# A change to a kernel

A Trainium2 kernel in raw Bass. Each change is traced through the code before it is run; then its result is given, and at the end why.

## The inputs

From the reference program:

~~~python
kernel_name = 'mk_seq_postln_d1_jaxref_r4_1cc643'
_drawn_inputs = setup_inputs
def setup_inputs(seed: int=0):
    np.random.seed(seed)
    _w = jnp.asarray
    def _L0_attn_setup():
        import jax, jax.numpy as jnp
        import numpy as np
        B, T, C = (4, 512, 256)
        H = 16
        D = C // H
        key = jax.random.key(seed)
        k1, k2, k3, k4, k5 = jax.random.split(key, 5)
        s = 0.02
        return {'x': jax.random.normal(k1, (B, T, C), dtype=jnp.float32), 'Wqkv': jax.random.normal(k2, (C, 3 * C), dtype=jnp.float32) * s, 'bqkv': jnp.zeros((3 * C,), dtype=jnp.float32), 'Wout': jax.random.normal(k3, (C, C), dtype=jnp.float32) * s, 'bout': jnp.zeros((C,), dtype=jnp.float32)}
    _L0_attn_in = _L0_attn_setup()
    def _L0_ffn_setup():
        import jax, jax.numpy as jnp
        import numpy as np
        D_IN, D_HID = (256, 1024)
        def _ternary(key, shape):
            return jax.random.randint(key, shape, -1, 2).astype(jnp.float32)
        def _tlin(x, w, s):
            return jnp.einsum('bsi,oi->bso', x, w) * s
        key = jax.random.key(seed)
        ks = jax.random.split(key, 12)
        inv = lambda fan: 1.0 / np.sqrt(fan).astype(np.float32)
        return {'x': jax.random.normal(ks[0], (4, 512, D_IN), dtype=jnp.float32), 'w1_w': _ternary(ks[1], (D_HID, D_IN)), 'w1_s': jax.random.uniform(ks[2], (D_HID,), dtype=jnp.float32) * inv(D_IN), 'w2_w': _ternary(ks[3], (D_HID, D_IN)), 'w2_s': jax.random.uniform(ks[4], (D_HID,), dtype=jnp.float32) * inv(D_IN), 'h1_w': _ternary(ks[5], (D_HID, D_HID)), 'h1_s': jax.random.uniform(ks[6], (D_HID,), dtype=jnp.float32) * inv(D_HID), 'h2_w': _ternary(ks[7], (D_HID, D_HID)), 'h2_s': jax.random.uniform(ks[8], (D_HID,), dtype=jnp.float32) * inv(D_HID), 'w3_w': _ternary(ks[9], (D_IN, D_HID)), 'w3_s': jax.random.uniform(ks[10], (D_IN,), dtype=jnp.float32) * inv(D_HID)}
    _L0_ffn_in = _L0_ffn_setup()
    _d = {'L0_attn_x': _L0_attn_in['x'], 'L0_attn_Wqkv': _L0_attn_in['Wqkv'], 'L0_attn_bqkv': _L0_attn_in['bqkv'], 'L0_attn_Wout': _L0_attn_in['Wout'], 'L0_attn_bout': _L0_attn_in['bout'], 'L0_ffn_w1_w': _L0_ffn_in['w1_w'], 'L0_ffn_w1_s': _L0_ffn_in['w1_s'], 'L0_ffn_w2_w': _L0_ffn_in['w2_w'], 'L0_ffn_w2_s': _L0_ffn_in['w2_s'], 'L0_ffn_h1_w': _L0_ffn_in['h1_w'], 'L0_ffn_h1_s': _L0_ffn_in['h1_s'], 'L0_ffn_h2_w': _L0_ffn_in['h2_w'], 'L0_ffn_h2_s': _L0_ffn_in['h2_s'], 'L0_ffn_w3_w': _L0_ffn_in['w3_w'], 'L0_ffn_w3_s': _L0_ffn_in['w3_s']}
    _x0 = _d['L0_attn_x']
    _d['L0_attn_x'] = jax.random.normal(jax.random.fold_in(jax.random.key(seed), 1), (16, 512, 256), dtype=_x0.dtype)
    del _x0
    return _d
def setup_inputs(seed=0):
    import zlib
    import numpy as np
    out = dict(_drawn_inputs(seed))
    spreads = {'L0_attn_bqkv': (0.0, 0.1), 'L0_attn_bout': (0.0, 0.1)}
    factors = {'L0_attn_Wqkv': 4.786,
     'L0_ffn_w1_w': 8.0,
     'L0_ffn_w1_s': 8.0,
     'L0_ffn_w2_w': 8.0,
     'L0_ffn_w2_s': 8.0,
     'L0_ffn_h1_w': 8.0,
     'L0_ffn_h1_s': 8.0,
     'L0_ffn_h2_w': 8.0,
     'L0_ffn_h2_s': 8.0,
     'L0_ffn_w3_w': 8.0,
     'L0_ffn_w3_s': 8.0}
    for name, (base, spread) in spreads.items():
        noise = np.random.default_rng([zlib.crc32(name.encode()), seed]).standard_normal(out[name].shape)
        drawn = base * np.exp(spread * noise) if base else spread * noise
        out[name] = jnp.asarray(drawn.astype(out[name].dtype))
    for name, factor in factors.items():
        out[name] = (out[name] * factor).astype(out[name].dtype)
    return out
~~~

## The kernel

This version passes the check below. Parts that the changes do not touch are left out, as marked.

~~~python
from contextlib import ExitStack
import numpy as np
import concourse.bass as bass
from concourse import mybir
F32 = mybir.dt.float32
F32R = mybir.dt.float32r
BF16 = mybir.dt.bfloat16
I32 = mybir.dt.int32
ACT = mybir.ActivationFunctionType
ALU = mybir.AluOpType
AX_X = mybir.AxisListType.X
P = 128
B, T, C = 16, 512, 256
H = 16
D = C // H
HID = 1024
SCALE = float(D) ** -0.5
EPS = 1e-5
NEG = -3.0e38
PIECE = 2048
LOW_BITS = 0xFFF
CB = C // P
KB = HID // P
TB = T // P
HALF = T // 2
G = 4
NG = H // G
PAIRS = G // 2
PARTS = 4
SROWS = PARTS * D
NM_ROWS = 2 * G
VW = D + 1
EXP_UNITS = [0, 4, 8, 10, 11]
MISC = 3
ORDER = """
# ... lines 36 to 79 left out
HEAD_ORDER = """
table:0:Exp:0 qk:0:0 raw:0:0 raw:0:1 raw:0:2 raw:0:3 raw:0:4 raw:0:5 columns:0 qk:0:1 raw:0:6 raw:0:7 raw:0:8
raw:0:9 raw:0:10 stack:0:0
max:0:0:3:0 max:0:0:3:1 v:0:0 max:0:0:3:2 max:0:0:3:3 v:0:1 max:0:0:2:0 max:0:0:2:1 stack:0:1 qk:0:2
max:0:0:2:2 max:0:0:2:3 max:0:0:1:0 max:0:0:1:1 v:0:2 max:0:0:1:2 max:0:0:1:3 max:0:0:0:0 max:0:0:0:1 v:0:3
max:0:0:0:2 max:0:0:0:3 neg_split:0:0 neg_max:0:0 qk:0:3 load_xT:1 weights:0:0 weights:0:1
exp:0:0:0 max:0:1:3:0 max:0:1:3:1 exp:0:0:1 max:0:1:3:2 max:0:1:3:3 exp:0:0:2 max:0:1:2:0 max:0:1:2:1
exp:0:0:3 max:0:1:2:2 max:0:1:2:3 exp:0:0:4 max:0:1:1:0 max:0:1:1:1 exp:0:0:5 max:0:1:1:2 bias:0 exp:0:0:6
max:0:1:1:3 exp:0:0:7 max:0:1:0:0 pv:0:0:0 exp:0:0:8 max:0:1:0:1 exp:0:0:9 max:0:1:0:2 pv:0:0:1 exp:0:0:10
max:0:1:0:3 neg_split:0:1 pv:0:0:2 pv:0:0:3 neg_max:0:1 stack:0:2 o_out:0:0 load_x:0 weights:0:2 weights:0:3
exp:0:1:0 max:0:2:3:0 max:0:2:3:1 exp:0:1:1 max:0:2:3:2 max:0:2:3:3 exp:0:1:2 max:0:2:2:0 max:0:2:2:1
exp:0:1:3 max:0:2:2:2 max:0:2:2:3 exp:0:1:4 max:0:2:1:0 max:0:2:1:1 exp:0:1:5 max:0:2:1:2 qk:1:0 exp:0:1:6
max:0:2:1:3 exp:0:1:7 max:0:2:0:0 pv:0:1:0 exp:0:1:8 max:0:2:0:1 exp:0:1:9 max:0:2:0:2 pv:0:1:1 exp:0:1:10
max:0:2:0:3 neg_split:0:2 pv:0:1:2 pv:0:1:3 neg_max:0:2 stack:0:3 o_out:0:1 weights:0:4 weights:0:5
exp:0:2:0 max:0:3:3:0 max:0:3:3:1 exp:0:2:1 max:0:3:3:2 max:0:3:3:3 exp:0:2:2 max:0:3:2:0 max:0:3:2:1
exp:0:2:3 max:0:3:2:2 max:0:3:2:3 exp:0:2:4 max:0:3:1:0 max:0:3:1:1 exp:0:2:5 max:0:3:1:2 qk:1:1 exp:0:2:6
max:0:3:1:3 exp:0:2:7 max:0:3:0:0 pv:0:2:0 exp:0:2:8 max:0:3:0:1 exp:0:2:9 max:0:3:0:2 pv:0:2:1 exp:0:2:10
max:0:3:0:3 neg_split:0:3 pv:0:2:2 pv:0:2:3 neg_max:0:3 stack:1:0 o_out:0:2 weights:0:6 weights:0:7
exp:0:3:0 max:1:0:3:0 max:1:0:3:1 exp:0:3:1 max:1:0:3:2 max:1:0:3:3 exp:0:3:2 max:1:0:2:0 max:1:0:2:1
exp:0:3:3 max:1:0:2:2 max:1:0:2:3 exp:0:3:4 max:1:0:1:0 max:1:0:1:1 exp:0:3:5 max:1:0:1:2 exp:0:3:6
max:1:0:1:3 exp:0:3:7 max:1:0:0:0 pv:0:3:0 exp:0:3:8 max:1:0:0:1 weight_test:0:0 weight_test:0:1 exp:0:3:9
max:1:0:0:2 pv:0:3:1 exp:0:3:10 max:1:0:0:3 neg_split:1:0 pv:0:3:2 pv:0:3:3 neg_max:1:0 o_out:0:3 den:0
stack:1:1 qk:1:2
weights:0:8 weights:0:9 weights:0:10 v:1:0 v:1:1 weight_test:0:2 weight_test:0:3 weight_test:0:4 rec_save:0
rec_load:0 v:1:2 v:1:3 den_turn:0 weight_test:0:5 weight_test:0:6 weight_test:0:7 weight_test:0:8
weight_test:0:9 weight_test:0:10 low_bits:0
"""
def plan(order):
    def value(word):
        return int(word) if word.lstrip("-").isdigit() else word
    steps = [[value(w) for w in entry.split(":")] for entry in order.split()]
    return [(s[0], s[1], tuple(s[2:])) for s in steps]
STEPS = plan(ORDER)
HEAD = plan(HEAD_ORDER)
PARTED = {"h1": 2, "h2": 2, "ffn_out": 1, "y": 1}
def bank_of(kind, off, args):
    return (kind, off, args[:PARTED[kind]]) if kind in PARTED else (kind, off, args)
def ring_banks(plan_steps):
    at, banks = 0, {}
    for kind, off, args in plan_steps:
        if kind == "den_turn":
            keys = [(kind, off, (m,)) for m in range(CB)]
        elif kind in ("qk", "v", "gu", "x1_turn", "neg_max", "bias", "weight_flag") or kind in PARTED:
# ... lines 123 to 130 left out
BANKS = ring_banks(STEPS)
BANKS["weight_flag", 0, ()] = BANKS["gu", -1, (0, 0)]
HEAD_BANKS = ring_banks(HEAD)
def qk_before(half):
    first = next(n for n, s in enumerate(STEPS) if s[0] == "gu" and s[2][0] == half)
    return sum(s[0] == "qk" for s in STEPS[:first]) - sum(s[0] == "qk" and s[1] == 0 for s in STEPS)
def gated_before(g):
    at = next(n for n, s in enumerate(STEPS) if s[0] == "qk" and s[2] == (g,))
    return sum(s[0] == "ffn_hi" for s in STEPS[:at])
def steps_of(i):
    if i == 0:
        return HEAD
    steps = [s for s in STEPS if i is None or 0 <= i + s[1] < B]
    if i == 1:
        steps.insert(next(n for n, s in enumerate(steps) if s[0] == "gu"), ("weight_flag", 0, ()))
    return steps
def banks_of(steps):
    return HEAD_BANKS if steps is HEAD else BANKS
def over(nc, base, name, shape, dt):
    return nc.alloc_sbuf_tensor_at(name, shape, dt, offset=base)
def build(nc, x, xT, w_qk, w_v, w_out, w_ffn, cols_in, b_out, s3, out):
    with ExitStack() as ctx:
        def sb(name, shape, dt=F32):
            return ctx.enter_context(nc.sbuf_tensor(name, shape, dt))
        def psum(name, shape):
            return ctx.enter_context(nc.psum_tensor(name, shape, F32))
        def sem(name):
            return ctx.enter_context(nc.semaphore(name))
        def dram(name, shape):
            return nc.dram_tensor(name, shape, F32, kind="Internal").ap()
# ... lines 161 to 165 left out
        FFN = (W1, W2, H1, H2, W3)
# ... lines 167 to 169 left out
        Qs = sb("Qs", [P, 2, PAIRS, 2, T], F32R)
        Ks = sb("Ks", [P, 2, PAIRS, T], F32R)
        Vo = sb("Vo", [P, TB, H, VW])
        o_at = nc.sbuf_base
        Osb = sb("Osb", [P, T])
# ... lines 175 to 182 left out
        Xlo = sb("Xlo", [P, KB, HALF], F32R)
        Yhi = sb("Yhi", [P, KB, HALF], F32R)
        Ylo = sb("Ylo", [P, KB, HALF], F32R)
        x1Thi = sb("x1Thi", [P, CB, T], F32R)
        x1Tlo = sb("x1Tlo", [P, CB, T], F32R)
        full_h = sb("full_h", [P, HALF])
        xz = sb("xz", [P, 2, TB, C])
# ... lines 190 to 192 left out
        c_hi = sb("c_hi", [P, T], F32R)
        full_g = over(nc, c_at, "full_g", [P, 2, HALF], F32)
        c_lo = sb("c_lo", [P, T], F32R)
# ... lines 196 to 204 left out
        bqk_c, bv_c = cols[:, 0:NG], cols[:, 4:6]
# ... lines 206 to 216 left out
        pM = psum("pM", [P, 2, T])
        pO = psum("pO", [P, T])
        ring = psum("ring", [P, MISC, T])
        raw = [dram(f"raw{n}", w.shape) for n, w in enumerate(w_ffn)]
        qk_d = dram("qk_d", [NG, P, PARTS, T])
# ... lines 222 to 227 left out
        const_rows, osb_set, pads = sem("const_rows"), sem("osb_set"), sem("pads")
        qk_saved, nm_in, o_moved = map(sem, ("qk_saved", "nm_in", "o_moved"))
        stack_in = [sem("stack_in0"), sem("stack_in1")]
        den_in, rec_saved, rec_in, stored = map(sem, ("den_in", "rec_saved", "rec_in", "stored"))
        qk_ready, v_ready, e_ready, m_ready, pv_done = map(sem, ("qk_ready", "v_ready", "e_ready", "m_ready", "pv_done"))
# ... lines 233 to 235 left out
        o_out, nm_done, x1_hi, v_copied = map(sem, ("o_out", "nm_done", "x1_hi", "v_copied"))
        qk_lo, m_done, m_split, gated, ffn_full, h_lo = map(sem, ("qk_lo", "m_done", "m_split", "gated", "ffn_full", "h_lo"))
        x1_lo, rc_done, o_norm, ln1, ln2 = map(sem, ("x1_lo", "rc_done", "o_norm", "ln1", "ln2"))
        mask_done, x_lo, xr_ready, ln1_pow, ln2_pow = map(sem, ("mask_done", "x_lo", "xr_ready", "ln1_pow", "ln2_pow"))
        consts, zeroed, cols_set, tested, passed = map(sem, ("consts", "zeroed", "cols_set", "tested", "passed"))
# ... lines 241 to 243 left out
        TABLES = sum(kind == "table" for kind, _, _ in STEPS)
        HEAD_TABLES = sum(kind == "table" for kind, _, _ in HEAD)
        SAVES = 16 * 5
        N_CONSTS = 10
        def need(eng, s, n):
            if not (isinstance(n, int) and n <= 0):
                eng.wait_ge(s, n)
        def held(eng):
            eng.sem_inc(passed, 1)
        def pipeline(eng, body):
            for i in (0, 1, 2):
                body(i, steps_of(i), i % 2)
            with nc.Fori(3, B - 2, 2, engines=bass.OrderedEngineSet([eng.engine]), hint_back_edge=True) as i:
                for n in range(2):
                    body(i + n, steps_of(None), (3 + n) % 2)
            for i in (B - 1, B, B + 1):
                body(i, steps_of(i), i % 2)
        def e_of(g, kt, p):
            return (g * TB + kt) * PAIRS + p
        def unit_of(g, kt, p):
            last = EXP_UNITS[kt] + (2 * p + 1 if kt < 2 else p if kt == 2 else 0)
            return g * EXP_UNITS[-1] + last
        def heads_of(u):
            kt = next(k for k in range(TB) if u < EXP_UNITS[k + 1])
            n = u - EXP_UNITS[kt]
            return kt, ([(n // 2, n % 2)] if kt < 2 else [(n, s) for s in range(2)] if kt == 2 else
                        [(p, s) for p in range(PAIRS) for s in range(2)])
        def pairs_done(u):
            kt, heads = heads_of(u)
            return kt, [p for p, s in heads if s == 1]
        def probs_of(kt, p):
            return (probs_b if kt % 2 else probs_a)[:, p]
        HEADS = NG * TB * G
        UNITS = NG * EXP_UNITS[-1]
        def u_of(kind, half, j):
            return (2 * half + (kind == "h2")) * KB + j
        def e_cols(kt):
            return T - kt * P
        def m_cols(t):
            return (t + 1) * P
        PIECES = [(n, k) for n, w in enumerate(FFN) for k in range(0, w.shape[1], PIECE // w.shape[2])]
        def pieces_of(n):
            return sum(m == n for m, _ in PIECES)
        def piece(p):
            n, k = PIECES[p]
            blocks = PIECE // FFN[n].shape[2]
            return n, slice(k, k + blocks), slice(k * P, (k + blocks) * P)
        block = ctx.enter_context(nc.Block())
        @block.sync
        def _(sp):
            sp.dma_start(Wqk[:], w_qk.rearrange("(c p) g n -> p c g n", p=P)).then_inc(wqk_in, 16)
            sp.dma_start(xTs[:], xT[0].rearrange("(c p) t -> p c t", p=P)).then_inc(xT_in, 16)
            sp.dma_start(cols[:], cols_in).then_inc(cols_loaded, 16)
            sp.wait_ge(osb_set, 2)
            for g in range(NG):
                sp.dma_start(qk_d[g, :, PARTS - 1], Osb[:]).then_inc(const_rows, 16)
            sp.dma_start(Wv[:], w_v.rearrange("(c p) n -> p c n", p=P)).then_inc(wv_in, 16)
            sp.dma_start(Wout[:], w_out.rearrange("(c p) n -> p c n", p=P)).then_inc(wout_in, 16)
            sp.dma_start(b_tot[:], b_out.rearrange("(a n) -> a n", a=1).broadcast_to([P, C])).then_inc(rows_in, 16)
            sp.dma_start(s3b[:], s3.rearrange("(a n) -> a n", a=1).broadcast_to([P, C])).then_inc(rows_in, 16)
            def move(i, steps, odd):
                for kind, off, a in steps:
# ... lines 306 to 314 left out
                    elif kind == "qk":
                        g, = a
                        sp.wait_ge(qk_lo, b * NG + g + 1)
                        for part, src, rows in ((0, c_hi, slice(0, P)), (1, c_hi, slice(0, G * D)), (1, c_lo, slice(G * D, P)),
                                                (2, c_lo, slice(0, G * D)), (2, c_hi, slice(G * D, P))):
                            sp.dma_start(qk_d[g, rows, part], src[rows].bitcast(F32)).then_inc(qk_saved, 16)
                    elif kind == "stack":
                        g, = a
                        slot = g % 2
                        sp.wait_ge(qk_saved, (b * NG + g + 1) * SAVES)
                        held(sp)
                        need(sp, e_ready, b * UNITS + (g - 1) * EXP_UNITS[-1])
                        if g < 2 and isinstance(b, int) and b == 0:
                            sp.wait_ge(const_rows, 16 * NG)
                        held(sp)
                        q_rows = qk_d[g, 0:G * D].rearrange("(p s d) r n -> s (d r) p n", p=PAIRS, s=2)
                        for s in range(2):
                            sp.dma_start(Qs[SROWS * s:SROWS * (s + 1), slot, :, s].bitcast(F32), q_rows[s]).then_inc(stack_in[slot], 16)
                        sp.dma_start(Ks[:, slot].bitcast(F32), qk_d[g, G * D:P].rearrange(
                            "(p s d) r n -> (s d r) p n", p=PAIRS, s=2)).then_inc(stack_in[slot], 16)
                    elif kind == "neg_max":
                        g, = a
                        sp.wait_ge(nm_done, b * NG + g + 1)
                        for j in range(G):
                            at = 64 * (j % 2) + PARTS - 1
                            sp.dma_start(Qs[at:at + PARTS + 1:PARTS, g % 2, j // 2, j % 2].bitcast(F32),
                                         nm[j:NM_ROWS:G].bitcast(F32)).then_inc(nm_in, 16)
                    elif kind == "o_out":
                        g, = a
                        sp.wait_ge(o_out, b * NG + g + 1)
                        held(sp)
                        if g == 0:
# ... lines 347 to 372 left out
        def _(pool):
            eye = probs_a[:, 0, 1, 0:P]
            nc.gpsimd.memset(eye, 0.0).then_inc(consts, 1)
            nc.gpsimd.memset(mask[:], 0.0).then_inc(consts, 1)
            heads = probs_a[2 * H:4 * H, 0, 0, 0:C].rearrange("h (e d) -> h e d", d=D)
            pool.wait_ge(consts, 2)
            nc.gpsimd.memset(probs_a[2 * H:4 * H, 0, 0, 0:C], 0.0).then_inc(consts, 1)
            pool.wait_ge(consts, 3)
            nc.gpsimd.memset(minus_half, -0.5).then_inc(consts, 1)
            nc.gpsimd.memset(ones_c, 1.0).then_inc(consts, 1)
            nc.gpsimd.memset(Vo[:], 1.0).then_inc(consts, 1)
            pool.wait_ge(consts, 6)
            nc.gpsimd.affine_select(out=eye, in_=eye, compare_op=ALU.not_equal, fill=1.0, base=0,
                                    pattern=[[-1, P]], channel_multiplier=1).then_inc(consts, 1)
            tri = mask[:, T - P:T]
            nc.gpsimd.affine_select(out=tri, in_=tri, compare_op=ALU.is_ge, fill=NEG, base=0,
                                    pattern=[[-1, P]], channel_multiplier=1).then_inc(consts, 1)
            for n in range(2):
                pool.wait_ge(consts, 8 + n)
                nc.gpsimd.affine_select(out=heads, in_=heads, compare_op=ALU.not_equal, fill=1.0, base=-n * H,
                                        pattern=[[-1, H], [0, D]], channel_multiplier=1).then_inc(consts, 1)
            def work(i, steps, odd):
                for kind, off, a in steps:
                    b = i + off
                    if kind == "exp":
                        g, u = a
                        kt, pairs = pairs_done(u)
                        if pairs:
                            pool.wait_ge(exp_done, b * UNITS + g * EXP_UNITS[-1] + u + 1)
                            held(pool)
                        for p in pairs:
                            tri_p = probs_of(kt, p)[:, :, 0:P]
                            nc.gpsimd.affine_select(out=tri_p, in_=tri_p, compare_op=ALU.is_ge, fill=0.0, base=0,
                                                    pattern=[[0, 2], [1, P]], channel_multiplier=-1).then_inc(mask_done, 1)
                    elif kind == "ffn_hi":
                        half, j = a
                        pool.wait_ge(x_hi, b * (2 * KB) + half * KB + j + 1)
                        nc.gpsimd.tensor_tensor(Xlo[:, j], full_g[:, j % 2], Xhi[:, j].bitcast(F32),
                                                ALU.subtract).then_inc(x_lo, 1)
                    elif kind == "load_x":
                        if isinstance(b, int) and b == 0:
                            pool.wait_ge(bias_done, 1)
                        pool.wait_ge(x_in, (b + 1) * 16)
                        for t in range(TB):
                            row = xz[:, (odd + off) % 2, t]
                            add_b = nc.gpsimd.tensor_tensor(row, row, b_tot[:], ALU.add)
                        add_b.then_inc(xr_ready, 1)
                    elif kind == "ln1_stats":
                        pool.wait_ge(ln1, b * LN1 + 6)
                        nc.gpsimd.tensor_tensor(rs1, rs1, minus_half, ALU.pow).then_inc(ln1_pow, 1)
                    elif kind == "ln2":
                        half, = a
                        pool.wait_ge(ln2, b * LN2 + 6 * half + 5)
                        nc.gpsimd.tensor_tensor(rs2, rs2, minus_half[:, 0:2], ALU.pow).then_inc(ln2_pow, 1)
            pipeline(pool, work)
        @block.scalar
        def _(act):
            act.wait_ge(consts, 5)
            def work(i, steps, odd):
                BANKS = banks_of(steps)
                for kind, off, a in steps:
                    b = i + off
                    if kind == "raw":
                        n, _, rows = piece(a[0])
                        nc.scalar.dma_start(raw[n][rows], w_ffn[n][rows]).then_inc(raw_in[n], 16)
                    elif kind == "weights":
                        n, blocks, rows = piece(a[0])
                        act.wait_ge(raw_in[n], 16 * pieces_of(n))
                        nc.scalar.dma_start(FFN[n][:, blocks].bitcast(F32),
                                            raw[n][rows].rearrange("(k p) n -> p k n", p=P)).then_inc(weights_in[n], 16)
                    elif kind == "exp":
                        g, u = a
# ... lines 445 to 457 left out
                    elif kind == "neg_max":
                        g, = a
                        act.wait_ge(nt_ready, b * NG + g + 1)
                        need(act, nm_in, (b * NG + g) * 64)
                        nc.scalar.activation(nm[:], ring[0:NM_ROWS, BANKS[kind, off, a]], ACT.Copy).then_inc(nm_done, 1)
                    elif kind == "qk":
                        g, = a
# ... lines 465 to 467 left out
                        need(act, qk_saved, (b * NG + g) * SAVES)
                        need(act, x_lo, (b - off - 1) * (2 * KB) + gated_before(g))
                        nc.scalar.activation(c_hi[:], ring[:, BANKS[kind, off, a]], ACT.Identity,
                                             bias=bqk_c[:, g:g + 1]).then_inc(qk_hi, 1)
                    elif kind == "v":
                        kt, = a
                        act.wait_ge(v_ready, b * TB + kt + 1)
                        need(act, pv_done, b * (NG * TB))
                        if isinstance(b, int) and b == 0:
                            act.wait_ge(consts, N_CONSTS)
                        nc.scalar.activation(
                            Vo[:, kt, :, 0:D], ring[:, BANKS[kind, off, a], 0:C].rearrange("p (h d) -> p h d", d=D),
                            ACT.Copy).then_inc(v_copied, 1)
                    elif kind == "o_out":
# ... lines 482 to 486 left out
                        elif g % 2:
                            need(act, ffn_full, (b - 1) * (2 * KB) + (g + 1) // 2 * KB)
                        nc.scalar.activation(Osb[:], pO[:], ACT.Copy).then_inc(o_out, 1)
                    elif kind == "x1_turn":
                        c, = a
                        act.wait_ge(xt_ready, b * CB + c + 1)
                        need(act, gu_ready, b * (2 * KB))
                        nc.scalar.activation(x1Thi[:, c], ring[:, BANKS[kind, off, a]], ACT.Copy).then_inc(x1_hi, 1)
                    elif kind == "gu":
                        half, j = a
# ... lines 497 to 499 left out
                        if j == 0:
                            groups = (b + 1) * NG + 2 * half + 1
                            act.wait_ge(o_moved, (min(groups, B * NG) if isinstance(b, int) else groups) * 80)
                        nc.scalar.activation(th[:, j % 2], ring[:, BANKS[kind, off, a], 0:HALF], ACT.Tanh,
                                             scale=s1_c[:, j:j + 1]).then_inc(tanh_done, 1)
# ... lines 505 to 528 left out
        def _(dve):
# ... lines 530 to 536 left out
            def work(i, steps, odd):
                BANKS = banks_of(steps)
                for kind, off, a in steps:
                    b = i + off
                    if kind == "columns":
                        dve.wait_ge(cols_loaded, 16)
                        dve.wait_ge(consts, N_CONSTS)
                        nc.vector.tensor_copy(ident[:], eye)
                        nc.vector.tensor_copy(sel[2 * H:4 * H].rearrange("h c n -> h (c n)"),
                                              probs_a[2 * H:4 * H, 0, 0, 0:C])
                        nc.vector.tensor_scalar(s1_c, s1_c, 0.5, None, ALU.mult).then_inc(cols_set, 1)
                        dve.wait_ge(const_rows, 16 * NG)
# ... lines 549 to 581 left out
                    elif kind == "neg_split":
# ... lines 583 to 588 left out
                        nc.vector.scalar_tensor_tensor(out=rest, in0=mx[:], scalar=-1.0, in1=top.bitcast(F32),
                                                       op0=ALU.mult, op1=ALU.subtract).then_inc(m_split, 1)
                    elif kind == "qk":
                        g, = a
                        dve.wait_ge(qk_hi, b * NG + g + 1)
                        nc.vector.scalar_tensor_tensor(
                            out=c_lo[:], in0=ring[:, BANKS[kind, off, a]], scalar=bqk_c[:, g:g + 1],
                            in1=c_hi[:].bitcast(F32), op0=ALU.add, op1=ALU.subtract).then_inc(qk_lo, 1)
                    elif kind == "x1_turn":
                        c, = a
                        dve.wait_ge(x1_hi, b * CB + c + 1)
                        nc.vector.tensor_tensor(x1Tlo[:, c], ring[:, BANKS[kind, off, a]], x1Thi[:, c].bitcast(F32),
                                                ALU.subtract).then_inc(x1_lo, 1)
                    elif kind == "gu":
                        half, j = a
# ... lines 604 to 606 left out
                        nc.vector.scalar_tensor_tensor(out=th[:, j % 2], in0=th[:, j % 2], scalar=1.0, in1=up,
                                                       op0=ALU.add, op1=ALU.mult).then_inc(gated, 1)
                        dve.wait_ge(gated, n + 1)
                        if j == 0:
                            saved = (b + 2) * NG + qk_before(half)
                            dve.wait_ge(qk_saved, (min(saved, B * NG) if isinstance(b, int) else saved) * SAVES)
# ... lines 613 to 697 left out
        def _(pe):
            RELEASE = {
# ... lines 700 to 712 left out
            def iteration(i, steps, odd, taken, general, ends=True):
                BANKS = banks_of(steps)
                def bank(kind, off, a, first=True):
                    n = BANKS[kind, off, a]
                    if not first:
                        return ring[:, n]
                    if n in taken:
                        last, last_off, last_a = taken[n]
                        s, per, nth = RELEASE[last](*last_a)
                        pe.wait_ge(s, (i + last_off) * per + nth)
                    taken[n] = (kind, off, a)
                    return ring[:, n]
                def parts(w, act):
                    return (w.bitcast(F32), act.bitcast(F32)) if general else (w, act)
                for kind, off, a in steps:
                    b = i + off
                    if kind == "exp":
                        g, u = a
                        kt, heads = heads_of(u)
                        n, slot, nth = e_cols(kt), g % 2, g * EXP_UNITS[-1] + u
                        if u == 0:
                            pe.wait_ge(nm_in, (b * NG + g + 1) * 64)
                        need(pe, exp_done, b * UNITS + nth - 1)
                        for p in sorted({p for p, _ in heads}):
                            wide = [k for k, (m, _) in enumerate(heads) if m == p]
                            first, last = heads[wide[0]][1], heads[wide[-1]][1]
                            mm = nc.tensor.matmul(pS[:, nth % 2, n * wide[0]:n * (wide[-1] + 1)],
                                                  Ks[:, slot, p, kt * P:(kt + 1) * P],
                                                  Qs[:, slot, p, first:last + 1, kt * P:T], start=True, stop=True)
                        mm.then_inc(e_ready, 1)
                    elif kind == "max":
                        g, t, h = a
                        n, slot = m_cols(t), g % 2
                        nth = b * HEADS + (g * TB + TB - 1 - t) * G + h
                        if isinstance(b, int) and b == 0 and nth == 0:
                            pe.wait_ge(pads, 2)
                        if t == TB - 1 and h == 0:
                            pe.wait_ge(stack_in[slot], (b * 2 + g // 2 + 1) * 48)
                        need(pe, m_done, nth - 1)
                        nc.tensor.matmul(pM[:, h % 2, 0:n], Qs[:, slot, h // 2, h % 2, t * P:(t + 1) * P],
                                         Ks[:, slot, h // 2, 0:n], start=True, stop=True).then_inc(m_ready, 1)
                    elif kind == "neg_max":
                        g, = a
                        pe.wait_ge(m_split, 2 * (b * NG + g + 1))
                        to = bank(kind, off, a)
                        for t in range(TB):
# ... lines 759 to 873 left out
            def ffn_iterations(taken, general):
                iteration(1, first[split:], 1, taken, general)
                iteration(2, steps_of(2), 0, taken, general)
                with nc.Fori(3, B - 2, 2, engines=bass.OrderedEngineSet([pe.engine]), hint_back_edge=True) as i:
                    for n in range(2):
                        iteration(i + n, steps_of(None), (3 + n) % 2, taken, general)
                for i in (B - 1, B, B + 1):
                    iteration(i, steps_of(i), i % 2, taken, general)
# ... lines 882 to 891 left out
def kernel(**inputs):
# ... lines 893 to 917 left out
    args = {n: nc.dram_tensor(f"in_{n}", v.shape, F32, kind="ExternalInput").ap() for n, v in arrays.items()}
    out = nc.dram_tensor("out_0", (B, T, C), F32, kind="ExternalOutput").ap()
# ... lines 920 to 924 left out
~~~

## The check

Each version is built for the chip and then run in the instruction-level simulator with its race detector on. The run must end, and the outputs must be finite and agree with the reference within bounds. A version can fail by a data race, a semaphore race, a deadlock, NaN or inf, wrong values, a read of memory that it has not written, or a refusal by the build. The simulator fills memory that was never written with NaN and refuses most reads of bytes that still belong to an earlier tile. The race detector takes semaphore waits and drains, with what follows from them, as order. Queue order serves between TensorE's matmuls and transposes, except in the row-tile case below; on another engine it does not order a compute instruction's write after an earlier compute instruction's read, whatever the distance. It also counts as data races, when nothing orders them, two engines on one PSUM bank and 32-partition quadrant, reads included; two matmuls from different row tiles of one tiling mode into one bank and quadrant; and two Pool instructions in which different Q7 cores both read or both write the same 16 partitions, the cores being counted from each operand's start partition. A wait on an engine's compute instruction covers its earlier compute instructions. Most reads of SBUF or PSUM bytes last written under another tensor's name are refused, padding included.

## Change 1, to the kernel above

~~~diff
--- before.py
+++ after.py
@@ -78,31 +78,31 @@
 h1:-1:1:7:1 ln2:-1:0 qk:1:2
 """
 HEAD_ORDER = """
-table:0:Exp:0 qk:0:0 raw:0:0 raw:0:1 raw:0:2 raw:0:3 raw:0:4 raw:0:5 columns:0 qk:0:1 raw:0:6 raw:0:7 raw:0:8
-raw:0:9 raw:0:10 stack:0:0
-max:0:0:3:0 max:0:0:3:1 v:0:0 max:0:0:3:2 max:0:0:3:3 v:0:1 max:0:0:2:0 max:0:0:2:1 stack:0:1 qk:0:2
-max:0:0:2:2 max:0:0:2:3 max:0:0:1:0 max:0:0:1:1 v:0:2 max:0:0:1:2 max:0:0:1:3 max:0:0:0:0 max:0:0:0:1 v:0:3
-max:0:0:0:2 max:0:0:0:3 neg_split:0:0 neg_max:0:0 qk:0:3 load_xT:1 weights:0:0 weights:0:1
-exp:0:0:0 max:0:1:3:0 max:0:1:3:1 exp:0:0:1 max:0:1:3:2 max:0:1:3:3 exp:0:0:2 max:0:1:2:0 max:0:1:2:1
-exp:0:0:3 max:0:1:2:2 max:0:1:2:3 exp:0:0:4 max:0:1:1:0 max:0:1:1:1 exp:0:0:5 max:0:1:1:2 bias:0 exp:0:0:6
-max:0:1:1:3 exp:0:0:7 max:0:1:0:0 pv:0:0:0 exp:0:0:8 max:0:1:0:1 exp:0:0:9 max:0:1:0:2 pv:0:0:1 exp:0:0:10
-max:0:1:0:3 neg_split:0:1 pv:0:0:2 pv:0:0:3 neg_max:0:1 stack:0:2 o_out:0:0 load_x:0 weights:0:2 weights:0:3
-exp:0:1:0 max:0:2:3:0 max:0:2:3:1 exp:0:1:1 max:0:2:3:2 max:0:2:3:3 exp:0:1:2 max:0:2:2:0 max:0:2:2:1
-exp:0:1:3 max:0:2:2:2 max:0:2:2:3 exp:0:1:4 max:0:2:1:0 max:0:2:1:1 exp:0:1:5 max:0:2:1:2 qk:1:0 exp:0:1:6
-max:0:2:1:3 exp:0:1:7 max:0:2:0:0 pv:0:1:0 exp:0:1:8 max:0:2:0:1 exp:0:1:9 max:0:2:0:2 pv:0:1:1 exp:0:1:10
-max:0:2:0:3 neg_split:0:2 pv:0:1:2 pv:0:1:3 neg_max:0:2 stack:0:3 o_out:0:1 weights:0:4 weights:0:5
-exp:0:2:0 max:0:3:3:0 max:0:3:3:1 exp:0:2:1 max:0:3:3:2 max:0:3:3:3 exp:0:2:2 max:0:3:2:0 max:0:3:2:1
-exp:0:2:3 max:0:3:2:2 max:0:3:2:3 exp:0:2:4 max:0:3:1:0 max:0:3:1:1 exp:0:2:5 max:0:3:1:2 qk:1:1 exp:0:2:6
-max:0:3:1:3 exp:0:2:7 max:0:3:0:0 pv:0:2:0 exp:0:2:8 max:0:3:0:1 exp:0:2:9 max:0:3:0:2 pv:0:2:1 exp:0:2:10
-max:0:3:0:3 neg_split:0:3 pv:0:2:2 pv:0:2:3 neg_max:0:3 stack:1:0 o_out:0:2 weights:0:6 weights:0:7
-exp:0:3:0 max:1:0:3:0 max:1:0:3:1 exp:0:3:1 max:1:0:3:2 max:1:0:3:3 exp:0:3:2 max:1:0:2:0 max:1:0:2:1
-exp:0:3:3 max:1:0:2:2 max:1:0:2:3 exp:0:3:4 max:1:0:1:0 max:1:0:1:1 exp:0:3:5 max:1:0:1:2 exp:0:3:6
-max:1:0:1:3 exp:0:3:7 max:1:0:0:0 pv:0:3:0 exp:0:3:8 max:1:0:0:1 weight_test:0:0 weight_test:0:1 exp:0:3:9
-max:1:0:0:2 pv:0:3:1 exp:0:3:10 max:1:0:0:3 neg_split:1:0 pv:0:3:2 pv:0:3:3 neg_max:1:0 o_out:0:3 den:0
-stack:1:1 qk:1:2
-weights:0:8 weights:0:9 weights:0:10 v:1:0 v:1:1 weight_test:0:2 weight_test:0:3 weight_test:0:4 rec_save:0
-rec_load:0 v:1:2 v:1:3 den_turn:0 weight_test:0:5 weight_test:0:6 weight_test:0:7 weight_test:0:8
-weight_test:0:9 weight_test:0:10 low_bits:0
+table:0:Exp:0 qk:0:0 qk:0:1 qk:0:2 raw:0:0 raw:0:1 raw:0:2 raw:0:3 raw:0:4 raw:0:5 raw:0:6 raw:0:7 raw:0:8
+raw:0:9 raw:0:10 columns:0 stack:0:0 stack:0:1 v:0:0 v:0:1 v:0:2 v:0:3 qk:0:3 load_xT:1 stack:0:2 bias:0
+load_x:0
+max:0:0:3:0 max:0:0:3:1 max:0:0:3:2 max:0:0:3:3 max:0:0:2:0 max:0:0:2:1 max:0:0:2:2 max:0:0:2:3 max:0:0:1:0
+max:0:0:1:1 max:0:0:1:2 max:0:0:1:3 max:0:0:0:0 max:0:0:0:1 max:0:0:0:2 max:0:0:0:3 neg_split:0:0 neg_max:0:0
+stack:0:3 weights:0:0 weights:0:1
+max:0:1:3:0 max:0:1:3:1 max:0:1:3:2 max:0:1:3:3 max:0:1:2:0 max:0:1:2:1 exp:0:0:0 max:0:1:2:2 max:0:1:2:3
+exp:0:0:1 max:0:1:1:0 max:0:1:1:1 exp:0:0:2 max:0:1:1:2 max:0:1:1:3 exp:0:0:3 max:0:1:0:0 max:0:1:0:1
+exp:0:0:4 max:0:1:0:2 max:0:1:0:3 exp:0:0:5 qk:1:0 exp:0:0:6 exp:0:0:7 pv:0:0:0 exp:0:0:8 exp:0:0:9 pv:0:0:1
+exp:0:0:10 neg_split:0:1 neg_max:0:1 pv:0:0:2 pv:0:0:3 o_out:0:0 weights:0:2 weights:0:3 stack:1:0
+max:0:2:3:0 max:0:2:3:1 max:0:2:3:2 max:0:2:3:3 max:0:2:2:0 max:0:2:2:1 exp:0:1:0 max:0:2:2:2 max:0:2:2:3
+exp:0:1:1 max:0:2:1:0 max:0:2:1:1 exp:0:1:2 max:0:2:1:2 max:0:2:1:3 exp:0:1:3 max:0:2:0:0 max:0:2:0:1
+exp:0:1:4 max:0:2:0:2 max:0:2:0:3 exp:0:1:5 qk:1:1 exp:0:1:6 exp:0:1:7 pv:0:1:0 exp:0:1:8 exp:0:1:9 pv:0:1:1
+exp:0:1:10 neg_split:0:2 neg_max:0:2 pv:0:1:2 pv:0:1:3 o_out:0:1 weights:0:4 weights:0:5 stack:1:1
+max:0:3:3:0 max:0:3:3:1 max:0:3:3:2 max:0:3:3:3 max:0:3:2:0 max:0:3:2:1 exp:0:2:0 max:0:3:2:2 max:0:3:2:3
+exp:0:2:1 max:0:3:1:0 max:0:3:1:1 exp:0:2:2 max:0:3:1:2 max:0:3:1:3 exp:0:2:3 max:0:3:0:0 max:0:3:0:1
+exp:0:2:4 max:0:3:0:2 max:0:3:0:3 exp:0:2:5 qk:1:2 exp:0:2:6 exp:0:2:7 pv:0:2:0 exp:0:2:8 exp:0:2:9 pv:0:2:1
+exp:0:2:10 neg_split:0:3 neg_max:0:3 pv:0:2:2 pv:0:2:3 o_out:0:2 weights:0:6 weights:0:7
+max:1:0:3:0 max:1:0:3:1 max:1:0:3:2 max:1:0:3:3 max:1:0:2:0 max:1:0:2:1 exp:0:3:0 max:1:0:2:2 max:1:0:2:3
+exp:0:3:1 max:1:0:1:0 max:1:0:1:1 exp:0:3:2 max:1:0:1:2 max:1:0:1:3 exp:0:3:3 max:1:0:0:0 max:1:0:0:1
+exp:0:3:4 max:1:0:0:2 max:1:0:0:3 exp:0:3:5 exp:0:3:6 exp:0:3:7 pv:0:3:0 exp:0:3:8 exp:0:3:9 pv:0:3:1
+exp:0:3:10 neg_split:1:0 neg_max:1:0 pv:0:3:2 pv:0:3:3 o_out:0:3 den:0
+weights:0:8 weights:0:9 weights:0:10 v:1:0 v:1:1 weight_test:0:0 weight_test:0:1 weight_test:0:2
+weight_test:0:3 weight_test:0:4 rec_save:0 rec_load:0 v:1:2 v:1:3 den_turn:0 weight_test:0:5 weight_test:0:6
+weight_test:0:7 weight_test:0:8 weight_test:0:9 weight_test:0:10 low_bits:0
 """
 def plan(order):
     def value(word):
@@ -180,19 +180,24 @@
         low_at = nc.sbuf_base
         Xhi = sb("Xhi", [P, KB, HALF], F32R)
         low = over(nc, low_at, "low_bits", [P, PIECE], I32)
+        xlo_at = nc.sbuf_base
         Xlo = sb("Xlo", [P, KB, HALF], F32R)
+        y_at = nc.sbuf_base
         Yhi = sb("Yhi", [P, KB, HALF], F32R)
         Ylo = sb("Ylo", [P, KB, HALF], F32R)
+        x1_at = nc.sbuf_base
         x1Thi = sb("x1Thi", [P, CB, T], F32R)
         x1Tlo = sb("x1Tlo", [P, CB, T], F32R)
         full_h = sb("full_h", [P, HALF])
+        Kx = over(nc, xlo_at, "Kx", [P, 2, PAIRS, T], F32R)
+        Qx = over(nc, y_at, "Qx", [P, 2, PAIRS, 2, T], F32R)
+        cx = over(nc, x1_at, "cx", [P, 2, 2, T], F32R)
         xz = sb("xz", [P, 2, TB, C])
         probs_a = sb("probs_a", [P, PAIRS, 2, T])
         probs_b = sb("probs_b", [P, PAIRS, 2, T - P])
         c_at = nc.sbuf_base
-        c_hi = sb("c_hi", [P, T], F32R)
+        c_own = sb("c", [P, 2, T], F32R)
         full_g = over(nc, c_at, "full_g", [P, 2, HALF], F32)
-        c_lo = sb("c_lo", [P, T], F32R)
         xTs = sb("xTs", [P, CB, T])
         n_at = nc.sbuf_base
         nm = sb("nm", [NM_ROWS, T], F32R)
@@ -227,7 +232,7 @@
         weights_in = [sem(f"weights_in{n}") for n in range(len(FFN))]
         const_rows, osb_set, pads = sem("const_rows"), sem("osb_set"), sem("pads")
         qk_saved, nm_in, o_moved = map(sem, ("qk_saved", "nm_in", "o_moved"))
-        stack_in = [sem("stack_in0"), sem("stack_in1")]
+        stack_in = [sem(f"stack_in{n}") for n in range(4)]
         den_in, rec_saved, rec_in, stored = map(sem, ("den_in", "rec_saved", "rec_in", "stored"))
         qk_ready, v_ready, e_ready, m_ready, pv_done = map(sem, ("qk_ready", "v_ready", "e_ready", "m_ready", "pv_done"))
         nt_ready, xt_ready, gu_ready, h_ready = map(sem, ("nt_ready", "xt_ready", "gu_ready", "h_ready"))
@@ -243,7 +248,7 @@
         LN1, LN2 = 7, 12
         TABLES = sum(kind == "table" for kind, _, _ in STEPS)
         HEAD_TABLES = sum(kind == "table" for kind, _, _ in HEAD)
-        SAVES = 16 * 5
+        SAVES = 16 * 4
         N_CONSTS = 10
         def need(eng, s, n):
             if not (isinstance(n, int) and n <= 0):
@@ -258,6 +263,16 @@
                     body(i + n, steps_of(None), (3 + n) % 2)
             for i in (B - 1, B, B + 1):
                 body(i, steps_of(i), i % 2)
+        def stacks(steps, off, g):
+            if steps is HEAD and off == 0 and g >= 2:
+                return Qx[:, g - 2], Kx[:, g - 2]
+            return Qs[:, g % 2], Ks[:, g % 2]
+        def stack_landed(steps, off, b, g):
+            if steps is HEAD and off == 0:
+                return stack_in[g], 48
+            return stack_in[g % 2], (b * 2 + g // 2) * 48
+        def halves(steps, off, g):
+            return cx[:, g - 1] if steps is HEAD and off == 0 and g in (1, 2) else c_own
         def e_of(g, kt, p):
             return (g * TB + kt) * PAIRS + p
         def unit_of(g, kt, p):
@@ -295,8 +310,8 @@
             sp.dma_start(xTs[:], xT[0].rearrange("(c p) t -> p c t", p=P)).then_inc(xT_in, 16)
             sp.dma_start(cols[:], cols_in).then_inc(cols_loaded, 16)
             sp.wait_ge(osb_set, 2)
-            for g in range(NG):
-                sp.dma_start(qk_d[g, :, PARTS - 1], Osb[:]).then_inc(const_rows, 16)
+            sp.dma_start(qk_d[:, :, PARTS - 1].rearrange("g p n -> p g n"),
+                         Osb[:].rearrange("p (a n) -> p a n", a=1).broadcast_to([P, NG, T])).then_inc(const_rows, 16)
             sp.dma_start(Wv[:], w_v.rearrange("(c p) n -> p c n", p=P)).then_inc(wv_in, 16)
             sp.dma_start(Wout[:], w_out.rearrange("(c p) n -> p c n", p=P)).then_inc(wout_in, 16)
             sp.dma_start(b_tot[:], b_out.rearrange("(a n) -> a n", a=1).broadcast_to([P, C])).then_inc(rows_in, 16)
@@ -315,29 +330,36 @@
                     elif kind == "qk":
                         g, = a
                         sp.wait_ge(qk_lo, b * NG + g + 1)
-                        for part, src, rows in ((0, c_hi, slice(0, P)), (1, c_hi, slice(0, G * D)), (1, c_lo, slice(G * D, P)),
-                                                (2, c_lo, slice(0, G * D)), (2, c_hi, slice(G * D, P))):
-                            sp.dma_start(qk_d[g, rows, part], src[rows].bitcast(F32)).then_inc(qk_saved, 16)
+                        c = halves(steps, off, g).bitcast(F32)
+                        q_rows, k_rows = slice(0, G * D), slice(G * D, P)
+                        sp.dma_start(qk_d[g, q_rows, 0], c[q_rows, 0]).then_inc(qk_saved, 16)
+                        sp.dma_start(qk_d[g, q_rows, 1:3], c[q_rows]).then_inc(qk_saved, 16)
+                        sp.dma_start(qk_d[g, k_rows, 0:2], c[k_rows]).then_inc(qk_saved, 16)
+                        sp.dma_start(qk_d[g, k_rows, 2], c[k_rows, 0]).then_inc(qk_saved, 16)
                     elif kind == "stack":
                         g, = a
-                        slot = g % 2
+                        Q, K = stacks(steps, off, g)
+                        landed, _ = stack_landed(steps, off, b, g)
                         sp.wait_ge(qk_saved, (b * NG + g + 1) * SAVES)
                         held(sp)
-                        need(sp, e_ready, b * UNITS + (g - 1) * EXP_UNITS[-1])
-                        if g < 2 and isinstance(b, int) and b == 0:
-                            sp.wait_ge(const_rows, 16 * NG)
+                        if steps is HEAD:
+                            need(sp, e_ready, off * (g + 1) * EXP_UNITS[-1])
+                            sp.wait_ge(const_rows, 16)
+                        else:
+                            need(sp, e_ready, b * UNITS + (g - 1) * EXP_UNITS[-1])
                         held(sp)
                         q_rows = qk_d[g, 0:G * D].rearrange("(p s d) r n -> s (d r) p n", p=PAIRS, s=2)
                         for s in range(2):
-                            sp.dma_start(Qs[SROWS * s:SROWS * (s + 1), slot, :, s].bitcast(F32), q_rows[s]).then_inc(stack_in[slot], 16)
-                        sp.dma_start(Ks[:, slot].bitcast(F32), qk_d[g, G * D:P].rearrange(
-                            "(p s d) r n -> (s d r) p n", p=PAIRS, s=2)).then_inc(stack_in[slot], 16)
+                            sp.dma_start(Q[SROWS * s:SROWS * (s + 1), :, s].bitcast(F32), q_rows[s]).then_inc(landed, 16)
+                        sp.dma_start(K.bitcast(F32), qk_d[g, G * D:P].rearrange(
+                            "(p s d) r n -> (s d r) p n", p=PAIRS, s=2)).then_inc(landed, 16)
                     elif kind == "neg_max":
                         g, = a
+                        Q, _ = stacks(steps, off, g)
                         sp.wait_ge(nm_done, b * NG + g + 1)
                         for j in range(G):
                             at = 64 * (j % 2) + PARTS - 1
-                            sp.dma_start(Qs[at:at + PARTS + 1:PARTS, g % 2, j // 2, j % 2].bitcast(F32),
+                            sp.dma_start(Q[at:at + PARTS + 1:PARTS, j // 2, j % 2].bitcast(F32),
                                          nm[j:NM_ROWS:G].bitcast(F32)).then_inc(nm_in, 16)
                     elif kind == "o_out":
                         g, = a
@@ -391,6 +413,9 @@
                 pool.wait_ge(consts, 8 + n)
                 nc.gpsimd.affine_select(out=heads, in_=heads, compare_op=ALU.not_equal, fill=1.0, base=-n * H,
                                         pattern=[[-1, H], [0, D]], channel_multiplier=1).then_inc(consts, 1)
+            pool.wait_ge(consts, N_CONSTS)
+            for s in range(2):
+                nc.gpsimd.memset(Qx[SROWS * (1 - s):SROWS * (2 - s), :, :, s].bitcast(F32), 0.0).then_inc(pads, 1)
             def work(i, steps, odd):
                 for kind, off, a in steps:
                     b = i + off
@@ -465,9 +490,11 @@
                         if isinstance(b, int) and b == 0 and g == 0:
                             act.wait_ge(cols_loaded, 16)
                         act.wait_ge(qk_ready, b * NG + g + 1)
-                        need(act, qk_saved, (b * NG + g) * SAVES)
+                        c = halves(steps, off, g)
+                        if c is c_own:
+                            need(act, qk_saved, (b * NG + g) * SAVES)
                         need(act, x_lo, (b - off - 1) * (2 * KB) + gated_before(g))
-                        nc.scalar.activation(c_hi[:], ring[:, BANKS[kind, off, a]], ACT.Identity,
+                        nc.scalar.activation(c[:, 0], ring[:, BANKS[kind, off, a]], ACT.Identity,
                                              bias=bqk_c[:, g:g + 1]).then_inc(qk_hi, 1)
                     elif kind == "v":
                         kt, = a
@@ -545,7 +572,7 @@
                         nc.vector.tensor_copy(sel[2 * H:4 * H].rearrange("h c n -> h (c n)"),
                                               probs_a[2 * H:4 * H, 0, 0, 0:C])
                         nc.vector.tensor_scalar(s1_c, s1_c, 0.5, None, ALU.mult).then_inc(cols_set, 1)
-                        dve.wait_ge(const_rows, 16 * NG)
+                        dve.wait_ge(const_rows, 16)
                         for c in range(CB):
                             spread = nc.vector.tensor_scalar(th[:, c, 0:P], eye, 0.0, bv_c[:, c:c + 1], ALU.mult, ALU.add)
                         spread.then_inc(cols_set, 1)
@@ -590,10 +617,11 @@
                                                        op0=ALU.mult, op1=ALU.subtract).then_inc(m_split, 1)
                     elif kind == "qk":
                         g, = a
+                        c = halves(steps, off, g)
                         dve.wait_ge(qk_hi, b * NG + g + 1)
                         nc.vector.scalar_tensor_tensor(
-                            out=c_lo[:], in0=ring[:, BANKS[kind, off, a]], scalar=bqk_c[:, g:g + 1],
-                            in1=c_hi[:].bitcast(F32), op0=ALU.add, op1=ALU.subtract).then_inc(qk_lo, 1)
+                            out=c[:, 1], in0=ring[:, BANKS[kind, off, a]], scalar=bqk_c[:, g:g + 1],
+                            in1=c[:, 0].bitcast(F32), op0=ALU.add, op1=ALU.subtract).then_inc(qk_lo, 1)
                     elif kind == "x1_turn":
                         c, = a
                         dve.wait_ge(x1_hi, b * CB + c + 1)
@@ -729,7 +757,8 @@
                     if kind == "exp":
                         g, u = a
                         kt, heads = heads_of(u)
-                        n, slot, nth = e_cols(kt), g % 2, g * EXP_UNITS[-1] + u
+                        n, nth = e_cols(kt), g * EXP_UNITS[-1] + u
+                        Q, K = stacks(steps, off, g)
                         if u == 0:
                             pe.wait_ge(nm_in, (b * NG + g + 1) * 64)
                         need(pe, exp_done, b * UNITS + nth - 1)
@@ -737,20 +766,21 @@
                             wide = [k for k, (m, _) in enumerate(heads) if m == p]
                             first, last = heads[wide[0]][1], heads[wide[-1]][1]
                             mm = nc.tensor.matmul(pS[:, nth % 2, n * wide[0]:n * (wide[-1] + 1)],
-                                                  Ks[:, slot, p, kt * P:(kt + 1) * P],
-                                                  Qs[:, slot, p, first:last + 1, kt * P:T], start=True, stop=True)
+                                                  K[:, p, kt * P:(kt + 1) * P],
+                                                  Q[:, p, first:last + 1, kt * P:T], start=True, stop=True)
                         mm.then_inc(e_ready, 1)
                     elif kind == "max":
                         g, t, h = a
-                        n, slot = m_cols(t), g % 2
+                        n = m_cols(t)
+                        Q, K = stacks(steps, off, g)
                         nth = b * HEADS + (g * TB + TB - 1 - t) * G + h
                         if isinstance(b, int) and b == 0 and nth == 0:
-                            pe.wait_ge(pads, 2)
+                            pe.wait_ge(pads, 4)
                         if t == TB - 1 and h == 0:
-                            pe.wait_ge(stack_in[slot], (b * 2 + g // 2 + 1) * 48)
+                            pe.wait_ge(*stack_landed(steps, off, b, g))
                         need(pe, m_done, nth - 1)
-                        nc.tensor.matmul(pM[:, h % 2, 0:n], Qs[:, slot, h // 2, h % 2, t * P:(t + 1) * P],
-                                         Ks[:, slot, h // 2, 0:n], start=True, stop=True).then_inc(m_ready, 1)
+                        nc.tensor.matmul(pM[:, h % 2, 0:n], Q[:, h // 2, h % 2, t * P:(t + 1) * P],
+                                         K[:, h // 2, 0:n], start=True, stop=True).then_inc(m_ready, 1)
                     elif kind == "neg_max":
                         g, = a
                         pe.wait_ge(m_split, 2 * (b * NG + g + 1))
~~~

### Trace

1. The hunks in order.
- `HEAD_ORDER`: `qk:0:0 qk:0:1 qk:0:2` come first, then `stack:0:0 stack:0:1`, the `v` steps, `qk:0:3`, `load_xT:1`, `stack:0:2`, `bias:0`, `load_x:0`; maxes lead exps by more; `stack:1:0`/`stack:1:1` move.
- Overlays `Kx` on `Xlo`, `Qx` on `Yhi`/`Ylo`, `cx` on `x1Thi`/`x1Tlo`; `c_hi`/`c_lo` become `c_own` [P, 2, T].
- `stack_in`: two semaphores become four.
- `SAVES` 80 becomes 64.
- Helpers `stacks`, `stack_landed`, `halves`.
- `const_rows`: four DMAs become one broadcast DMA, count 16.
- SP `qk`, `stack`, `neg_max`: four save DMAs; new Q/K sources; new `e_ready` waits.
- Pool: two memsets of `Qx` pads, on `pads`.
- ACT/DVE `qk`: write `c[:, 0]`, `c[:, 1]`; ACT waits for `qk_saved` only if `c is c_own`.
- DVE `columns`: `const_rows` 16.
- PE `exp`/`max`: Q, K from `stacks`; `pads` 4.

2. Sizes. `Kx` is 2·2·512·4 = 8192 B, `Xlo` 8·256·4 = 8192 B. `Qx` is 2·2·2·512·4 = 16384 B, `Yhi`+`Ylo` 16384 B. `cx` is 2·2·512·4 = 8192 B, `x1Thi`+`x1Tlo` 8192 B. `c_own` is 4096 B, which is `c_hi` plus `c_lo`. The overlays fit exactly and add no space.

3. The saves. Formerly part 0 was hi for all rows, part 1 hi for q rows and lo for k rows, part 2 lo for q and hi for k. Now q rows get part 0 = `c[q_rows, 0]` and parts 1:3 = (hi, lo); k rows get parts 0:2 = (hi, lo) and part 2 = hi. The contents are the same, in four DMAs of 16, so 64 per group agrees with `SAVES`.

4. `const_rows`. One DMA writes `qk_d[:, :, 3]` for all g, from `Osb` repeated by a step of 0 on the source. The Trainium skill's DMA page permits a repeated source; the destination names each element once. Its 16 agrees with both printed waits of 16. `Osb` was set before, by `sp.wait_ge(osb_set, 2)`.

5. `stack_in` counts. HEAD with off 0 gives 48 on each of the four semaphores, and PE waits for 48 on `stack_in[g]`. For b=1, g=0: `(1*2+0)*48` = 96 = 48 (b=0, g=0) + 48. For b=1, g=2: 144 on semaphore 0, which has had 48+48+48. For b=2, g=0: 192 = 48+96+48. The last, b=15, g=3: 31·48 on semaphore 1, which received 48 from b=0 and 30·48 since. The counts hold, and the four semaphores keep four b=0 stacks from filling each other's count.

6. Is the same care kept for `qk_saved`, which remains one semaphore? Take SP's HEAD order. It issues four DMAs for `qk:0:0` after `sp.wait_ge(qk_lo, 1)`, four for `qk:0:1` after `qk_lo` 2, four for `qk:0:2` after `qk_lo` 3, then reaches `stack:0:0` with `sp.wait_ge(qk_saved, (b * NG + g + 1) * SAVES)` = 64. By then 12 DMAs, worth 192, have been issued on `qk_saved`.

7. What could keep group 1's saves from being issued before group 0's have landed? In the earlier version ACT's `need(act, qk_saved, (b * NG + g) * SAVES)` did so: at g=1 it waited for all 80 of group 0 before writing `c_hi`, hence before `qk_hi`, `qk_lo` and SP's next saves. Now `halves` returns `cx[:, g - 1]` for g = 1 and 2 in HEAD, so `if c is c_own:` is false and that wait is skipped. PE's `qk` outputs go to the three banks of `ring`, and bank release hangs on the compute of a `qk`, not on its save. DVE waits only for `qk_hi`. SP's waits on `qk_lo` are for DVE completions. No printed line orders group 1's DMAs after group 0's completion.

8. Does the SP queue order the completions? The Trainium skill's DMA page states that completion is not FIFO per issuing engine, that a DMA's semaphore rises engine by engine, and that with two DMAs in flight on one semaphore an early wait can pass on the later one's increments. Hence 64 on `qk_saved` can be, for instance, 60 from group 0 and 4 from group 1. `q_rows` has 64 partitions, so each such save uses up to 16 engines, finishing independently. The wait of `stack:0:0` can therefore be met by different increments, and the stack DMA may read `qk_d[0]` before it is complete.

9. Likewise `stack:0:1` waits for 128 while group 2's four DMAs may be in flight. `stack:0:2` comes after `qk:0:3`; ACT's wait there is 3·64 = 192, all that was issued until then, and SP issues group 3's saves only after `qk_lo` 4, so 192 is complete before anything adds to it. `stack:0:3` at 256: `qk:1:0` comes later on SP and its ACT wait is 256. Only the first two stack waits are exposed.

10. Could SP's lines left out between those steps close it? The kinds between `qk:0:2` and `stack:0:0` are `raw` and `columns`. `raw` is issued by ACT, and `columns` is handled on DVE. Part of `move` is left out; a wait there would have to be for the full 192 to close step 8, and no printed line shows one.

11. The other new accesses. `Qx` pads: the memsets cover partitions 64:128 for s=0 and 0:64 for s=1, complementing the stack DMAs on `SROWS * s`, and PE's first max waits for `pads` 4. `neg_max` writes through `stacks` into the same Q that `exp` reads, after `nm_in`. `stack:1:0` waits for `e_ready` 1·1·11 = 11 and `stack:1:1` for 22, when the group 0 and group 1 exps on `Qs` slots 0 and 1 have finished; the maxes of those groups precede them on PE. Neither waits for itself: `exp:0:0:10` needs `nm_in` from `neg_max:0:0`, earlier on SP.

12. Reuse of the overlays. `cx` is read by saves covered by ACT's wait of 192 at `qk:0:3`, before ACT ever writes `x1Thi`. `Qx` and `Kx` are last read by PE in `exp:0:3`, whose results feed the attention output before the FFN writes `Xlo`, `Yhi` and `Ylo` in iteration 1; those names are rewritten before their own reads.

13. Forecast. The shapes, counts and overlays close. What stays open is the `qk_saved` wait of 64 at `stack:0:0`, and 128 at `stack:0:1`, with later groups' DMAs incrementing the same semaphore and nothing ordering them after the wait. This is structural, not dependent on a particular timing, and it occurs near the start of the run. It is a wait that different increments can meet; the unordered read of `qk_d` is its consequence. The likeliest outcome is a semaphore race.

Verdict before the run: it fails with a semaphore race (chance of passing: 9 in 100).

### Result

The version failed with a semaphore race.

~~~text
SemaphoreRace: SP (I-87) waits for semaphore $120 qk_saved >= 64, which can be met by SP (I-72) (incremented it to 16), SP (I-73) (incremented it to 32), SP (I-74) (incremented it to 48), SP (I-75) (incremented it to 64) and also by SP (I-82) (incremented it to 144), SP (I-83) (incremented it to 160), SP (I-84) (incremented it to 176), SP (I-85) (incremented it to 192): on hardware the wait may pass after either.
~~~

## Trying a fix

Steps 6 to 9 found it: I-87 is `stack:0:0` wanting 64, I-72 to I-75 are group 0's saves, I-82 to I-85 group 2's. Both exposed waits must count all 192 issued. Separately, Pool's offset `Qx` memset needs a wait before `load_x:0`, whose cores overlap it.

~~~diff
--- before.py
+++ after.py
@@ -341,5 +341,6 @@
                         Q, K = stacks(steps, off, g)
                         landed, _ = stack_landed(steps, off, b, g)
-                        sp.wait_ge(qk_saved, (b * NG + g + 1) * SAVES)
+                        saved = b * NG + g + 1
+                        sp.wait_ge(qk_saved, (max(saved, 3) if steps is HEAD else saved) * SAVES)
                         held(sp)
                         if steps is HEAD:
@@ -417,4 +418,5 @@
             for s in range(2):
                 nc.gpsimd.memset(Qx[SROWS * (1 - s):SROWS * (2 - s), :, :, s].bitcast(F32), 0.0).then_inc(pads, 1)
+            pool.wait_ge(pads, 4)
             def work(i, steps, odd):
                 for kind, off, a in steps:
~~~

At `stack:0:0` and `stack:0:1` exactly twelve saves have been issued, so 192 needs every one; group 3's saves follow both waits. PE's `qk` steps need no stack, so no cycle arises. `pool.wait_ge(pads, 4)` orders the 64-partition memsets before `load_x:0`. Its other two increments likely come from start-up code independent of Pool's work; that and the left-out lines are the remaining risk. Chance of passing: 80 in 100.

The patched version passed the check.

The run confirms that waiting for 192 clears the race; the patched version was not run on a chip. "must count all 192" is too strong: a semaphore per group would also do. The patch cures the fault but adds order: `stack:0:0` and `stack:0:1` give up overlap with later groups' saves. `pool.wait_ge(pads, 4)` was not tested alone, so its need is unproven; its other increments were guessed from left-out lines.

## Why change 1 failed

The deciding rule is the Trainium skill's, on its DMA page: with two DMAs in flight on one semaphore, early completions of the later fill the earlier's count. Before the change, ACT's wait for `(b * NG + g) * SAVES` kept one group in flight. A run on a chip can go wrong too: the page reports stale data on trn2 from this pattern, and here the stack DMA could read `qk_d[0]` early (not run).

The trace in hindsight. Steps 6 to 8 decided it. Step 8's example takes its 4 from group 1, whereas the message lists group 2; both are later groups on the same semaphore.

Step 7's remark on bank release rests on `RELEASE`, which is left out, and step 10 on the left-out part of `move`; the result settles that nothing there ordered group 2's saves after the wait.

The second exposed wait, 128 at `stack:0:1`, goes unnamed in the message; in the patched version it asks for 192 and is gone. The failing run left the overlays and pads of steps 11 and 12 unsettled. The patched version passed with them in place, but also with a Pool wait that step 11 did not consider, so the pass does not show whether the pads were ordered without it. Step 13's list of what stays open misses this: the memset that starts at partition 64 is served by other Q7 cores than those that serve the same partitions in `load_x:0`, and no printed line of change 1 orders the two.

To carry over. When a change gives successive DMA groups separate buffers and so drops a reuse wait, check whether that wait also kept later groups off a shared completion semaphore: where a wait asks for less than the total issued and nothing orders the later increments after the ones that it counts, restore that order, give each group in flight its own semaphore, or raise the wait to the total.
